# A change to a kernel

A Trainium2 kernel in raw Bass. Each change is traced through the code before it is run; then its result is given, and at the end why.

## The inputs

From the reference program:

~~~python
kernel_name = 'mk_adj_preln_d2_adj_256_c91f43'
~~~

The reference program's inputs, by name, type and shape:

~~~text
x: float32 [16, 1024, 256]
adj: int32 [16, 1024, 1024]
L0_gnn_a_0: float32 [256, 1]
L0_gnn_a_1: float32 [256, 1]
L0_gnn_a_2: float32 [256, 1]
L0_gnn_a_3: float32 [256, 1]
L1_gnn_W: float32 [4, 256, 64]
L1_gnn_a_src: float32 [4, 5, 64]
L1_gnn_a_dst: float32 [4, 5, 64]
L1_gnn_bias: float32 [4, 64]
L1_gnn_ln_gamma: float32 [4, 64]
L1_gnn_ln_beta: float32 [4, 64]
~~~

## The kernel

This version passes the check below. Parts that the changes do not touch are left out, as marked.

~~~python
from contextlib import ExitStack
from itertools import count
import concourse.bass as bass
from concourse import mybir
ALU = mybir.AluOpType
ACT = mybir.ActivationFunctionType
F32 = mybir.dt.float32
F32R = mybir.dt.float32r
BF16 = mybir.dt.bfloat16
I32 = mybir.dt.int32
U8 = mybir.dt.uint8
U32 = mybir.dt.uint32
AX_X = mybir.AxisListType.X
P = 128
B, N, D = 16, 1024, 256
R = N // P
C = D // P
K0 = 4
H, E, T1 = 4, 64, 5
HT = H * T1
WN = D + 2 * HT
WF = D + 2 * H
LN_EPS = 1e-5
HEAD_EPS = 1e-6
SLOPE0, SLOPE1 = 0.2, 0.01
NEG0, NEG1 = -9000000000000000.0, -1000000000.0
BIG = 2.0 ** 90
SPREAD = 40.0
CAP = 44.0
UNITS = R * H
Q_RING = 4
ADJ_RING = 2
TINY = 2.0 ** -100
LIMIT = 2.0 ** 80
HI_LO = ("hi", "lo")
PRODUCTS = ((0, 0), (1, 0), (0, 1))
UNIT_PLAN = [(0, 0)] * 4 + [(0, 8), (4, 4), (4, 4), (4, 0)]
END_PLAN = (2, 2)
class Steps:
    def __init__(self, eng, sem, start=0):
        self.eng, self.sem, self.start, self.n = eng, sem, start, 0
    def did(self, ins):
        ins.then_inc(self.sem, 1)
        self.n += 1
    def settle(self):
        self.eng.wait_ge(self.sem, self.start + self.n)
def constants(nc, ctx, ins):
    sb = lambda name, shape, dt: ctx.enter_context(nc.sbuf_tensor(name, shape, dt))
    sem = lambda name: ctx.enter_context(nc.semaphore(name))
# ... lines 50 to 63 left out
    with ExitStack() as own:
        tb = lambda name, shape, dt: own.enter_context(nc.sbuf_tensor(name, shape, dt))
        pb = lambda name, shape: own.enter_context(nc.psum_tensor(name, shape, F32))
        sm = lambda name: own.enter_context(nc.semaphore(name))
# ... lines 68 to 81 left out
        def _(sp):
            for h in range(H):
                sp.dma_start(wa[:, :, h * E:(h + 1) * E],
                             ins["L1_gnn_W"][h].rearrange("(c p) e -> p c e", p=P)).then_inc(w_in, 16)
            for k_, name in enumerate(["L0_gnn_a_0", "L0_gnn_a_1", "L0_gnn_a_2", "L0_gnn_a_3"]):
                sp.dma_start(aT[:, :, k_:k_ + 1],
                             ins[name].rearrange("(c p) o -> p c o", p=P),
                             allow_slow_non_contiguous=True).then_inc(w_in, 16)
            sp.wait_ge(w_in, 16 * (H + K0))
        @block.scalar
        def _(act):
            for i, name in enumerate(["L1_gnn_a_src", "L1_gnn_a_dst"]):
                act.dma_start(attn_rows[i * HT:(i + 1) * HT, :],
                              ins[name].rearrange("h t e -> (h t) e")).then_inc(attn_in, 16)
            for i, name in enumerate(["L1_gnn_bias", "L1_gnn_ln_gamma", "L1_gnn_ln_beta"]):
                act.dma_start(rows[:, i, :], ins[name].rearrange("(o h) e -> o (h e)", o=1)).then_inc(rows_in, 16)
            act.wait_ge(rows_in, 48)
# ... lines 99 to 157 left out
def general_path(nc, k, ins, out, flag):
    x, adj = ins["x"], ins["adj"]
    ident, aT, wa, bgb, eps = (k[n] for n in ("ident", "aT", "wa", "bgb", "eps"))
    with ExitStack() as ctx:
        sb = lambda name, shape, dt: ctx.enter_context(nc.sbuf_tensor("g_" + name, shape, dt))
        pb = lambda name, shape: ctx.enter_context(nc.psum_tensor("g_" + name, shape, F32))
        sem = lambda name: ctx.enter_context(nc.semaphore("g_" + name))
# ... lines 165 to 175 left out
        S = sb("S", [P, N], F32)
# ... lines 177 to 212 left out
        def stand(signal, value):
            nc.vector.wait_ge(signal, value)
            nc.vector.memset(idle[:], 0.0)
        def guarded(eng, body):
            if flag is None:
                body()
            else:
                need = eng.value_load(flag, min_val=0, max_val=1)
                with eng.If(need > 0):
                    body()
        @block.sync
        def _(sp):
            def body():
                with sp.Fori(0, B) as b:
                    sp.wait_ge(out_stored, b * (16 * R) + 1)
                    sp.dma_start(xs[:], x[b, :, :].rearrange("(r p) d -> p r d", p=P)).then_inc(x_in, 16)
                    for layer in range(2):
                        with sp.Fori(0, R) as t:
                            sp.wait_ge(masked, b * (2 * R) + layer * R + t + 1)
                            sp.dma_start(adj_t[:], adj[b, bass.ts(t, P), :]).then_inc(adj_in, 16)
                            if layer:
                                sp.wait_ge(out_ready, b * R + t + 1)
                                sp.dma_start(out[b, bass.ts(t, P), :], ot[:]).then_inc(out_stored, 16)
                sp.wait_ge(out_stored, 16 * R * B + 1)
            guarded(sp, body)
        @block.gpsimd
        def _(pool):
            def body():
                pool.memset(sel[:], 0.0).then_inc(sel_zero, 1)
                pool.wait_ge(sel_zero, 1)
                pool.affine_select(out=sel[:], in_=sel[:], compare_op=ALU.not_equal, fill=1.0, base=-HT,
                                   pattern=[[-1, HT], [0, P]], channel_multiplier=1).then_inc(sel_ready, 1)
            guarded(pool, body)
        @block.tensor
        def _(pe):
            def transpose_h(n):
                pe.wait_ge(h_ready, n)
                for r in range(R):
                    for c in range(C):
                        last = pe.transpose(ps_e[:, 2 * c + r // 4, (r % 4) * P:(r % 4 + 1) * P],
                                            hs[:, r, c * P:(c + 1) * P], ident[:])
                last.then_inc(hT_psum, 1)
            def transpose_p():
                for j in range(R):
                    last = pe.transpose(ps_t[:, j // 4, (j % 4) * P:(j % 4 + 1) * P],
                                        probs[:, j * P:(j + 1) * P], ident[:])
                return last
# ... lines 260 to 320 left out
            def norm(n):
                act.wait_ge(stats_ready, n)
                act.activation(sd[:], mv[:, :, 1], ACT.Sqrt, bias=eps[:, 0:1]).then_inc(sd_ready, 1)
                act.wait_ge(norm_ready, n)
                for r in range(R):
                    last = act.activation(hs[:, r, :], xs[:, r, :], ACT.Relu,
                                          bias=shift[:, r:r + 1], scale=rstd[:, r:r + 1])
                last.then_inc(h_ready, 1)
# ... lines 329 to 490 left out
def need(eng, signal, value):
    if not isinstance(value, int) or value > 0:
        eng.wait_ge(signal, value)
def plain_path(nc, k, ins, out, flag):
# ... lines 495 to 497 left out
    with ExitStack() as ctx:
        sb = lambda name, shape, dt=F32: ctx.enter_context(nc.sbuf_tensor("f_" + name, shape, dt))
        pb = lambda name, shape, dt=F32: ctx.enter_context(nc.psum_tensor("f_" + name, shape, dt))
# ... lines 501 to 550 left out
        S = {n: ctx.enter_context(nc.semaphore("f_" + n)) for n in (
            "ptlo_ready hlo_ready hlo2_ready hhi_ready "
            "x_in adj0_in adj1_in out_stored "
            "e_ready mt_psum pt_psum o_ready hT_psum h1T_psum pj_ready ut_psum ub_psum unit_done head_psum "
            "pos_ready mt_ready p_ready pt_ready h0_ready h1_ready hT_ready h1T_ready hw_ready ex_ready ut_ready ub_ready nT_ready "
            "t_ready x1_ready x1_step ln1_step st0_ready st1_ready sh0_ready sh1_ready ahT_ready ends_ready arg_ready parts_ready "
            "q_ready head_step head_done y_ready hvar_ready yn_ready tail_step arg_step ln_step worst_ready good_step "
# ... lines 558 to 560 left out
        def passes(eng, one_pass):
            one_pass(0, 0, True, False, False, True)
            one_pass(1, 1, True, True, False, True)
            last = B - 2 if B % 2 == 0 else B - 1
            if last > 2:
                with eng.Fori(2, last, 2) as g:
                    one_pass(g, 0, True, True, True, True)
                    one_pass(g + 1, 1, True, True, True, True)
            for g in range(max(last, 2), B + 2):
                one_pass(g, g % 2, g < B, g <= B, True, g + 1 < B)
        @block.sync
        def _(sp):
            def load_x(g, p):
                need(sp, S["xb_ready"], g - 1)
                need(sp, S["h1_ready"], g - 1)
                sp.dma_start(xs[p][:], x[g, :, :].rearrange("(r p) d -> p r d", p=P)).then_inc(S["x_in"], 16)
            def one_pass(g, p, do0, do1, do2, more):
                for r in range(R):
                    n = g * R + r
                    if do0:
                        need(sp, S["off_ready"], n - ADJ_RING + 1)
                        sp.dma_start(adj_t[r % ADJ_RING][:], adj[g, r * P:(r + 1) * P, :]).then_inc(S[f"adj{r % ADJ_RING}_in"], 16)
                    if r == 6 and more:
                        load_x(g + 1, 1 - p)
                    if r == 6 and do2:
                        need(sp, S["out_ready"], g - 1)
                        sp.dma_start(out[g - 2, :, :].rearrange("(r p) d -> p r d", p=P), y[:]).then_inc(S["out_stored"], 16)
# ... lines 588 to 591 left out
        def _(pe):
            def turn_h(g, p, c):
                if c == 0:
                    need(pe, S["h0_ready"], g + 1)
                    need(pe, S["t_ready"], g * R)
                else:
                    need(pe, S["ahT_ready"], g * 2 * C + 2)
                for r in range(R):
                    last = pe.transpose(e_ps[:, r // 4, (r % 4) * P:(r % 4 + 1) * P], hf[:, r, c * P:(c + 1) * P], ident[:])
                last.then_inc(S["hT_psum"], 1)
            def turn_mask(g, r, turned_u):
                n = g * R + r
                need(pe, S["off_ready"], n + 1)
                need(pe, S["mt_ready"], n)
                need(pe, S["ut_ready"], turned_u)
                for j in range(R):
                    last = pe.transpose(m_ps[:, j * P:(j + 1) * P], off[r % ADJ_RING][:, j * P:(j + 1) * P], identb[:])
                last.then_inc(S["mt_psum"], 1)
# ... lines 610 to 627 left out
            def turn_p(m, r, heads, spread_):
                need(pe, S["p_ready"], m + 1)
                need(pe, S["ptlo_ready"], m)
                need(pe, S["head_done"], heads)
                need(pe, S["ub_ready"], spread_)
                for j in range(R):
                    last = pe.transpose(t_ps[:, j // 4, (j % 4) * P:(j % 4 + 1) * P], ps[r % 2][:, j * P:(j + 1) * P], ident[:])
                last.then_inc(S["pt_psum"], 1)
# ... lines 636 to 642 left out
                        need(pe, S["hlo_ready"], g + 1)
                        need(pe, S["hlo2_ready"], g + 1)
                    for j in range(R):
                        last = pe.matmul(o_ps[:, 0:D], pT[a][:, j, :], hs[b][:, j, :],
                                         start=(i == 0 and j == 0), stop=(i == 2 and j == R - 1))
                last.then_inc(S["o_ready"], 1)
            def turn_h1(g, c):
                if c == 0:
                    need(pe, S["h1_ready"], g + 1)
                    need(pe, S["nT_ready"], g * H)
                else:
                    need(pe, S["h1T_ready"], g * C + 1)
                for r in range(R):
                    last = pe.transpose(n_ps[:, r // 4, (r % 4) * P:(r % 4 + 1) * P], h1[:, r, c * P:(c + 1) * P], ident[:])
                last.then_inc(S["h1T_psum"], 1)
            def project(g):
                need(pe, S["h1T_ready"], g * C + C)
                for r in range(R):
                    if r >= 2:
                        need(pe, S["hw_ready"], g * R + r - 1)
                    for c in range(C):
                        last = pe.matmul(n_ps[:, r % 2, 0:WF], h1T[:, c, r * P:(r + 1) * P], wf[:, c, :],
                                         start=(c == 0), stop=(c == C - 1))
                    last.then_inc(S["pj_ready"], 1)
            def turn_u(g, n):
                need(pe, S["mt_ready"], n)
                need(pe, S["parts_ready"], g + 1)
                for r in range(R):
                    last = pe.transpose(m_ps[0:3 * H, r * P:(r + 1) * P], parts[:, r, :, :].rearrange("p k h -> p (k h)"), identb[:])
                last.then_inc(S["ut_psum"], 1)
            def spread_u(g, m, h):
                if h == 0:
                    need(pe, S["ut_ready"], g + 1)
                    need(pe, S["hw_ready"], g * R + R)
                if h == 1:
                    need(pe, S["ptlo_ready"], m)
                if h == 2:
                    need(pe, S["t_ready"], min(m + 1, B * R) if isinstance(m, int) else m + 1)
                if h == 3:
                    need(pe, S["ub_ready"], g * H + 2)
                for half_ in range(2):
                    last = pe.matmul(spread_in[h][:, half_, :], pick[:, h, :], uT[:, half_ * 512:(half_ + 1) * 512],
                                     start=True, stop=True)
                last.then_inc(S["ub_psum"], 1)
            def unit(g, u):
                h, j = u // R, u % R
                need(pe, S["q_ready"], g * UNITS + u + 1)
                if u == 0:
                    need(pe, S["hb_ready"], g + 1)
                    need(pe, S["ub_ready"], g * H + 1)
                if j == 0:
                    need(pe, S["nT_ready"], g * H + h)
                for half_ in range(2):
                    last = pe.matmul(n_ps[0:E + 1, half_, :], hb[:, j, h, :], qs[u % Q_RING][:, half_ * 512:(half_ + 1) * 512],
                                     start=(j == 0), stop=(j == R - 1))
                last.then_inc(S["unit_done"], 1)
            def turn_head(g, h, m):
                need(pe, S["nT_ready"], g * H + h + 1)
                need(pe, S["ptlo_ready"], m)
                for i in range(R):
                    last = pe.transpose(num()[:, i // 4, i % 4, :], nT[:, i * P:(i + 1) * P], ident[0:E + 1, 0:E + 1])
                last.then_inc(S["head_psum"], 1)
            def one_pass(g, p, do0, do1, do2, more):
                todo = list(range(UNITS)) if do1 else []
                def units(count_):
                    for _ in range(count_ if todo else 0):
                        unit(g - 1, todo.pop(0))
                for r in range(R):
                    n = g * R + r
                    m = n if do0 or (do1 and r == 0) else B * R
                    before = (do0 and r > 0) or (do1 and r == 0)
                    heads = (g - 1) * H - 1 if r == 0 else (g - 1) * H + max(r - 5, 0)
                    if do0 and r != 4:
                        turn_mask(g, r, g if r > 4 else g - 1)
                    if before:
                        turn_p(n - 1, r - 1 if r else R - 1, heads, (g - 1) * H if r < 5 else g * H)
                    if do1 and r == 4:
                        turn_u(g - 1, n if do0 else B * R)
                    if do0:
                        scores(g, p, r)
                    if do0 and r == 4:
                        turn_mask(g, r, g)
                    if do1 and r == 4:
                        spread_u(g - 1, m, 0)
                        spread_u(g - 1, m, 1)
                    if r == 0 and do2:
                        turn_head(g - 2, H - 1, m)
                    if do1:
                        if r == 2:
                            turn_h1(g - 1, 0)
                        if r == 3:
                            project(g - 1)
                        if r >= 5:
                            turn_head(g - 1, r - 5, m)
                    units(UNIT_PLAN[r][0])
                    if before:
                        sum0(n - 1, g if r else g - 1)
                    if do1 and r == 2:
                        turn_h1(g - 1, 1)
                    if do1 and r == 4:
                        spread_u(g - 1, m, 2)
                        spread_u(g - 1, m, 3)
                    units(UNIT_PLAN[r][1])
                for c in range(C):
                    if more:
                        turn_h(g + 1, 1 - p, c)
                    units(END_PLAN[c])
                assert not todo
            turn_h(0, 0, 0)
            turn_h(0, 0, 1)
            passes(pe, one_pass)
        @block.scalar
        def _(act):
            def norm(g, xt, ht, shift_sig, done, rstd, shift, out_free, free_value, rows):
                if 0 in rows:
                    need(act, shift_sig, g + 1)
                    need(act, out_free, free_value)
                for r in rows:
                    last = act.activation(ht[:, r, :], xt[:, r, :], ACT.Relu, bias=shift[:, r:r + 1], scale=rstd[:, r:r + 1])
                if R - 1 in rows:
                    last.then_inc(done, 1)
            def norm0(g, p, rows):
                if 0 in rows:
                    need(act, S["hlo_ready"], g)
                    need(act, S["hlo2_ready"], g)
                norm(g, xs[p], hf, S["sh0_ready"], S["h0_ready"], rstd0, shift0, S["hT_psum"], g * C, rows)
            def split_h(g):
                need(act, S["o_ready"], g * R)
                act.activation(hs[0][:].rearrange("p r d -> p (r d)"), hf[:].rearrange("p r d -> p (r d)"), ACT.Copy)\
                    .then_inc(S["hhi_ready"], 1)
            def norm1(g, p, rows):
                if 0 in rows:
                    need(act, S["q_ready"], g * UNITS)
                norm(g, xs[p], h1, S["sh1_ready"], S["h1_ready"], rstd1, shift1, S["h1T_psum"], g * C, rows)
            def copy_hT(g, c):
                need(act, S["hT_psum"], g * C + c + 1)
                for half_ in range(2):
                    cols = slice(half_ * 512, (half_ + 1) * 512)
                    act.activation(hT[0][:, c, cols], e_ps[:, half_, :], ACT.Copy)
                    act.activation(ahT[0][:, c, cols], e_ps[:, half_, :], ACT.Copy, scale=aT[:, c, 0:1]).then_inc(S["hT_ready"], 1)
            def positive(n):
                need(act, S["e_ready"], n + 1)
                need(act, S["t_ready"], n)
                act.activation(pos[:], flat(e_ps[:]), ACT.Relu, scale=4.0).then_inc(S["pos_ready"], 1)
            def copy_pT(m):
                need(act, S["pt_psum"], m + 1)
                need(act, S["o_ready"], m)
                act.activation(pT[0][:].rearrange("p j i -> p (j i)"), flat(t_ps[:]), ACT.Copy).then_inc(S["pt_ready"], 1)
            def copy_mT(g, p, r):
                need(act, S["mt_psum"], g * R + r + 1)
                if r == 0:
                    need(act, S["q_ready"], (g - 1) * UNITS)
                act.activation(mT[p][:, :, r * P:(r + 1) * P], m_ps[:].rearrange("p (j i) -> p j i", j=R), ACT.Identity,
                               bias=one[:], scale=1.0 / BIG).then_inc(S["mt_ready"], 1)
            def exponent(n, r):
                need(act, S["t_ready"], n + 1)
                need(act, S["x1_ready"], n - 1)
                act.activation(ps[r % 2][:], ps[r % 2][:], ACT.Exp, bias=nm[:, r:r + 1], scale=-1.0,
                               accum_out=rs[r % 2][:]).then_inc(S["p_ready"], 1)
            def copy_h1T(g, c):
                need(act, S["h1T_psum"], g * C + c + 1)
                act.activation(h1T[:, c, :], flat(n_ps[:]), ACT.Copy).then_inc(S["h1T_ready"], 1)
            def copy_hw(g, rows):
                if 0 in rows:
                    need(act, S["y_ready"], g)
                    need(act, S["hbias_ready"], g)
                for r in rows:
                    need(act, S["pj_ready"], g * R + r + 1)
                    act.activation(hw[:, r, :], n_ps[:, r % 2, 0:WF], ACT.Copy).then_inc(S["hw_ready"], 1)
            def factors(g):
                need(act, S["arg_ready"], g + 1)
                need(act, S["unit_done"], g * UNITS)
                act.activation(U[:], argc[:], ACT.Exp).then_inc(S["ex_ready"], 1)
                act.activation(hb[:, :, :, E], argb[:], ACT.Exp).then_inc(S["ex_ready"], 1)
                act.activation(V[:], argb[:], ACT.Exp, scale=-(1.0 - SLOPE1)).then_inc(S["ex_ready"], 1)
            def copy_uT(g):
                need(act, S["ut_psum"], g + 1)
                act.activation(uT[:], m_ps[0:3 * H, :], ACT.Copy).then_inc(S["ut_ready"], 1)
            def copy_u(g, h):
                if h == 0:
                    need(act, S["q_ready"], g * UNITS)
                need(act, S["ub_psum"], g * H + h + 1)
                act.activation(ub[h], flat(spread_in[h][:]), ACT.Copy).then_inc(S["ub_ready"], 1)
            def copy_head(g, h):
                need(act, S["unit_done"], g * UNITS + (h + 1) * R)
                need(act, S["head_psum"], g * H + h)
                act.activation(nT[:], flat(n_ps[0:E + 1]), ACT.Copy).then_inc(S["nT_ready"], 1)
            def one_pass(g, p, do0, do1, do2, more):
                for r in range(R):
                    n = g * R + r
                    if do0 and r == 1:
                        split_h(g)
                    if (do0 and r > 0) or (do1 and r == 0):
                        copy_pT(n - 1)
                    if more and r == 6:
                        norm0(g + 1, 1 - p, range(0, 5))
                    if do1 and r == 4:
                        copy_uT(g - 1)
                    if do0 and r != 4:
                        copy_mT(g, p, r)
                    if do1 and r == 1:
                        norm1(g - 1, 1 - p, range(0, 2))
                    if do0:
                        positive(n)
                    if do0 and r == 4:
                        copy_mT(g, p, r)
                    if do1 and r == 1:
                        norm1(g - 1, 1 - p, range(2, 4))
                    if more and r == 6:
                        norm0(g + 1, 1 - p, range(5, R))
                    if do1 and r == 2:
                        copy_h1T(g - 1, 0)
                    if do1 and r == 3:
                        copy_hw(g - 1, range(2))
                    if do1 and r == 4:
                        for h in range(H):
                            copy_u(g - 1, h)
                    if do0:
                        exponent(n, r)
                    if do1 and r == 1:
                        norm1(g - 1, 1 - p, range(4, R))
                    if do1 and r == 2:
                        copy_h1T(g - 1, 1)
                    if do1 and r == 3:
                        copy_hw(g - 1, range(2, R))
                        factors(g - 1)
                    if do1 and 4 <= r < 7:
                        copy_head(g - 1, r - 4)
                if more:
                    copy_hT(g + 1, 0)
                    copy_hT(g + 1, 1)
                if do1:
                    copy_head(g - 1, H - 1)
            norm0(0, 0, range(R))
            copy_hT(0, 0)
            copy_hT(0, 1)
            passes(act, one_pass)
        @block.vector
        def _(dve):
            def stand(signal, value):
                if isinstance(value, int):
                    need(dve, signal, value)
                else:
                    dve.wait_ge(signal, value)
                    dve.memset(idle[:, bass.ts(next(turns) % 16, 1)], 0.0)
            def aggregate(mvx, stx, st_sig, step, value):
                stand(step, value)
                for r in range(R):
                    last = dve.bn_aggr(mvx[:, r, :], stx[:, r, :])
                last.then_inc(st_sig, 1)
            def shifted(g, mvx, rstd, shift, rstd_sig, sh_sig):
                need(dve, rstd_sig, g + 1)
                dve.scalar_tensor_tensor(shift[:], mvx[:, :, 0], -1.0, rstd[:], ALU.mult, ALU.mult).then_inc(sh_sig, 1)
            def stats0_(g, p):
                need(dve, S["x_in"], g * 16 + 16)
                need(dve, S["h0_ready"], g)
                for r in range(R):
                    last = dve.bn_stats(stats0[:, r, :], xs[p][:, r, :])
                last.then_inc(S["ln_step"], 1)
                aggregate(mv0, stats0, S["st0_ready"], S["ln_step"], g + 1)
            def scale_hT(g, c):
                for half_ in range(2):
                    cols = slice(half_ * 512, (half_ + 1) * 512)
                    need(dve, S["hT_ready"], (g * C + c) * 2 + half_ + 1)
                    dve.tensor_tensor(hT[1][:, c, cols], e_ps[:, half_, :], hT[0][:, c, cols], ALU.subtract)
                    dve.scalar_tensor_tensor(ahT[1][:, c, cols], e_ps[:, half_, :], aT[:, c, 0:1], ahT[0][:, c, cols],
                                             ALU.mult, ALU.subtract).then_inc(S["ahT_ready"], 1)
            def rest_of_p(m):
                need(dve, S["pt_ready"], m + 1)
                dve.tensor_tensor(pT[1][:].rearrange("p j i -> p (j i)"), flat(t_ps[:]),
                                  pT[0][:].rearrange("p j i -> p (j i)"), ALU.subtract).then_inc(S["ptlo_ready"], 1)
            def rest_of_h(g):
                need(dve, S["hhi_ready"], g + 1)
                dve.tensor_tensor(hs[1][:, 0:4, :], hf[:, 0:4, :], hs[0][:, 0:4, :], ALU.subtract).then_inc(S["hlo_ready"], 1)
            def leaky(n, r):
                need(dve, S["pt_psum"], n - 1)
                stand(S["pos_ready"], n + 1)
                dve.tensor_tensor_reduce(ps[r % 2][:], flat(e_ps[:]), pos[:], -SLOPE0, 3.0e38, ALU.add, ALU.min,
                                         nm[:, r:r + 1]).then_inc(S["t_ready"], 1)
            def add0(m, p, r):
                need(dve, S["p_ready"], m + 1)
                dve.reciprocal(rinv[:], rs[r % 2][:]).then_inc(S["x1_step"], 1)
                need(dve, S["o_ready"], m + 1)
                need(dve, S["x1_step"], m + 1)
                dve.scalar_tensor_tensor(xs[p][:, r, :], o_ps[:, 0:D], rinv[:], xs[p][:, r, :], ALU.mult, ALU.add)\
                    .then_inc(S["x1_ready"], 1)
                need(dve, S["x1_ready"], m + 1)
                dve.bn_stats(stats1[:, r, :], xs[p][:, r, :]).then_inc(S["ln1_step"], 1)
            def arguments(g):
                need(dve, S["hw_ready"], g * R + R)
                d = hw[:, :, D + H:WF]
                dve.tensor_reduce(ends[:, 0:H], d.rearrange("p r h -> p h r"), AX_X, ALU.max)
                dve.tensor_reduce(ends[:, H:2 * H], d.rearrange("p r h -> p h r"), AX_X, ALU.min, negate=True).then_inc(S["ends_ready"], 1)
                need(dve, S["all_ready"], g + 1)
                top = all_ends[:, 0:H].unsqueeze(1).broadcast_to([P, R, H])
                dve.tensor_tensor(spread[:, bass.ds(g, 1), :].rearrange("p o h -> p (o h)"), all_ends[:, 0:H], all_ends[:, H:2 * H], ALU.add)\
                    .then_inc(S["good_step"], 1)
                dve.tensor_tensor(argd[:], d, top, ALU.subtract)
                dve.tensor_tensor(argu[:], hw[:, :, D:D + H], top, ALU.add).then_inc(S["arg_step"], 1)
                need(dve, S["arg_step"], g * 5 + 1)
                dve.tensor_scalar(argb[:], argd[:], -CAP, None, ALU.max)
                dve.tensor_scalar(argc[:], argu[:], 1.0 - SLOPE1, CAP, ALU.mult, ALU.min).then_inc(S["arg_ready"], 1)
            def split_u(g):
                need(dve, S["ex_ready"], g * 3 + 3)
                dve.tensor_copy(parts[:, :, 0, :], U[:]).then_inc(S["arg_step"], 1)
                need(dve, S["arg_step"], g * 5 + 2)
                dve.tensor_tensor(rest[:, 0], U[:], parts[:, :, 0, :], ALU.subtract).then_inc(S["arg_step"], 1)
                need(dve, S["arg_step"], g * 5 + 3)
                dve.tensor_copy(parts[:, :, 1, :], rest[:, 0]).then_inc(S["arg_step"], 1)
                need(dve, S["arg_step"], g * 5 + 4)
                dve.tensor_tensor(rest[:, 1], rest[:, 0], parts[:, :, 1, :], ALU.subtract).then_inc(S["arg_step"], 1)
                need(dve, S["arg_step"], g * 5 + 5)
                dve.tensor_copy(parts[:, :, 2, :], rest[:, 1]).then_inc(S["parts_ready"], 1)
            def weigh(g, p, u):
                h, j = u // R, u % R
                if j == 0:
                    need(dve, S["ub_ready"], g * H + h + 1)
                if u == 0:
                    need(dve, S["mt_ready"], g * R + R)
                need(dve, S["unit_done"], g * UNITS + u - Q_RING + 1)
                dve.scalar_tensor_tensor(qs[u % Q_RING][:], ub[h], V[:, j, h:h + 1], mT[p][:, j, :], ALU.max, ALU.mult)\
                    .then_inc(S["q_ready"], 1)
            def head(g, h):
                need(dve, S["head_psum"], g * H + h + 1)
                dve.tensor_scalar(nsum[:].rearrange("p (a r) -> p a r", a=2), num()[:, :, :, E], TINY, None, ALU.max)\
                    .then_inc(S["head_step"], 1)
                need(dve, S["head_step"], (g * H + h) * 2 + 1)
                dve.reciprocal(ninv[:], nsum[:]).then_inc(S["head_step"], 1)
                if h == 0:
                    need(dve, S["out_stored"], g * 16)
                need(dve, S["head_step"], (g * H + h) * 2 + 2)
                dve.tensor_tensor(y[:, :, h * E:(h + 1) * E].rearrange("p (a r) e -> p a r e", a=2), num()[:, :, :, 0:E],
                                  ninv[:].rearrange("p (a r) -> p a r", a=2).unsqueeze(3).broadcast_to([P, 2, 4, E]), ALU.mult)\
                    .then_inc(S["head_done"], 1)
            def add1(g):
                need(dve, S["head_done"], g * H + H)
                dve.scalar_tensor_tensor(y[:], y[:], 0.0, hw[:, :, 0:D], ALU.max, ALU.add).then_inc(S["y_ready"], 1)
            def tail_stats(g, rows):
                if 0 in rows:
                    need(dve, S["y_ready"], g + 1)
                for i in range(rows[0] * H, (rows[-1] + 1) * H):
                    last = dve.bn_stats(hst[:, i, :], y[:, i // H, (i % H) * E:(i % H + 1) * E])
                if R - 1 in rows:
                    last.then_inc(S["tail_step"], 1)
            def tail_variance(g):
                need(dve, S["tail_step"], g * 4 + 1)
                dve.tensor_tensor(hsum[:], hst[:, :, 1], hst[:, :, 4], ALU.add)
                dve.tensor_tensor(hdif[:], hst[:, :, 1], hst[:, :, 4], ALU.subtract)
                dve.tensor_tensor(hm2[:], hst[:, :, 2], hst[:, :, 5], ALU.add).then_inc(S["tail_step"], 1)
                need(dve, S["tail_step"], g * 4 + 2)
                dve.scalar_tensor_tensor(hsq[:], hdif[:], 0.25, hdif[:], ALU.mult, ALU.mult).then_inc(S["tail_step"], 1)
                need(dve, S["tail_step"], g * 4 + 3)
                dve.scalar_tensor_tensor(hvar[:], hm2[:], 1.0 / E, hsq[:], ALU.mult, ALU.add).then_inc(S["hvar_ready"], 1)
            wide = lambda a: a[:].unsqueeze(2).broadcast_to([P, R * H, E])
            ye = y[:].rearrange("p r (h e) -> p (r h) e", h=H)
            def tail_centre(g):
                dve.scalar_tensor_tensor(ye, wide(hsum), -0.5, ye, ALU.mult, ALU.add).then_inc(S["tail_step"], 1)
            def tail_norm(g):
                need(dve, S["hrstd_ready"], g + 1)
                need(dve, S["tail_step"], g * 4 + 4)
                dve.tensor_tensor(ye, ye, wide(hrstd), ALU.mult).then_inc(S["yn_ready"], 1)
            def one_pass(g, p, do0, do1, do2, more):
                todo = list(range(UNITS)) if do1 else []
                def units(count_):
                    for _ in range(count_ if todo else 0):
                        weigh(g - 1, 1 - p, todo.pop(0))
                for r in range(R):
                    n = g * R + r
                    if (do0 and r > 2) or (do1 and r == 0):
                        rest_of_p(n - 1)
                    units(UNIT_PLAN[r][0])
                    if do0:
                        leaky(n, r)
                    if do1 and r >= 5:
                        head(g - 1, r - 5)
                    if do2 and r == 0:
                        head(g - 2, H - 1)
                    ahead = min(UNIT_PLAN[r][1], Q_RING) if r < R - 1 else len(todo)
                    units(ahead)
                    if do1 and r == 3:
                        arguments(g - 1)
                        split_u(g - 1)
                    if (do0 and r > 0) or (do1 and r == 0):
                        add0(n - 1, p if r else 1 - p, r - 1 if r else R - 1)
                    if do1 and r == 0:
                        need(dve, S["h1_ready"], g - 1)
                        aggregate(mv1, stats1, S["st1_ready"], S["ln1_step"], g * R)
                    if do0 and r == 0:
                        rest_of_h(g)
                        rest_of_p(n)
                    if do2 and r == 0:
                        add1(g - 2)
                    if do1 and r == 0:
                        shifted(g - 1, mv1, rstd1, shift1, S["rstd1_ready"], S["sh1_ready"])
                    if do2 and r == 0:
                        tail_stats(g - 2, range(0, 2))
                    if do2 and r == 1:
                        tail_stats(g - 2, range(2, 4))
                    if do0 and r == 1:
                        rest_of_p(n)
                    if do2 and r == 1:
                        tail_stats(g - 2, range(4, R))
                        tail_variance(g - 2)
                    if do2 and r == 2:
                        tail_centre(g - 2)
                    if do2 and r == 2:
                        tail_norm(g - 2)
                    if r == 5 and more:
                        stats0_(g + 1, 1 - p)
                    units(UNIT_PLAN[r][1] - ahead if r < R - 1 else 0)
                    if r == 5 and more:
                        shifted(g + 1, mv0, rstd0, shift0, S["rstd0_ready"], S["sh0_ready"])
                if do0:
                    stand(S["t_ready"], g * R + R)
                    dve.tensor_reduce(worst[:, bass.ds(g, 1)], nm[:], AX_X, ALU.max, apply_absolute_value=True)\
                        .then_inc(S["worst_ready"], 1)
                for c in range(C):
                    if more:
                        scale_hT(g + 1, c)
            stats0_(0, 0)
            shifted(0, mv0, rstd0, shift0, S["rstd0_ready"], S["sh0_ready"])
            scale_hT(0, 0)
            scale_hT(0, 1)
            passes(dve, one_pass)
            dve.wait_ge(S["worst_ready"], B)
            dve.wait_ge(S["good_step"], B)
            dve.tensor_scalar(good[:, 0:B], worst[:], LIMIT, None, ALU.is_lt)
            dve.tensor_scalar(good[:, B:], spread[:].rearrange("p g h -> p (g h)"), SPREAD, None, ALU.is_le).then_inc(S["good_step"], 1)
            dve.wait_ge(S["good_step"], B + 1)
            dve.tensor_reduce(bad[:, 0:1], good[:], AX_X, ALU.min).then_inc(S["good_step"], 1)
            dve.wait_ge(S["good_step"], B + 2)
            dve.tensor_scalar(bad[:, 0:1], bad[:, 0:1], -1.0, 1.0, ALU.mult, ALU.add).then_inc(S["good_step"], 1)
            dve.wait_ge(S["bad_ready"], 1)
            dve.tensor_copy(flag, bad[0:1, 1:2])
        @block.gpsimd
        def _(pool):
            def stand(signal, value):
                if isinstance(value, int):
                    need(pool, signal, value)
                else:
                    pool.wait_ge(signal, value)
                    pool.tensor_tensor(idle_p[:, bass.ts(next(turns) % 16, 1)], one[:], one[:], ALU.add)
            def inverse_root(g, var, eps_col, signal, ve, ve_ready, out_, ready, n):
                need(pool, signal, g + 1)
                pool.tensor_tensor(ve[:], var, eps[:, eps_col:eps_col + 1].broadcast_to([P, n]), ALU.add).then_inc(ve_ready, 1)
                need(pool, ve_ready, g + 1)
                pool.tensor_tensor(out_[:], ve[:], half[:, 0:n], ALU.pow).then_inc(ready, 1)
            def root0(g):
                inverse_root(g, mv0[:, :, 1], 0, S["st0_ready"], var0, S["var0_ready"], rstd0, S["rstd0_ready"], R)
            def missing(n, g, r):
                need(pool, S["e_ready"], n - ADJ_RING + 1)
                need(pool, S["mt_psum"], n - ADJ_RING + 1)
                stand(S[f"adj{r % ADJ_RING}_in"], g * (16 * R // ADJ_RING) + (r // ADJ_RING + 1) * 16)
                pool.tensor_scalar(off[r % ADJ_RING][:], adj_t[r % ADJ_RING][:].bitcast(U32), BIG, -BIG, ALU.mult, ALU.add)\
                    .then_inc(S["off_ready"], 1)
            by_head = lambda a: a.rearrange("p r (h e) -> p r h e", h=H)
            over_rows = lambda i: bgb[:, i, :].unsqueeze(1).broadcast_to([P, R, D])
            def ends_all(g):
                stand(S["ends_ready"], g + 1)
                pool.partition_all_reduce(all_ends[:], ends[:], P, bass.bass_isa.ReduceOp.max).then_inc(S["all_ready"], 1)
            def add_bias(g):
                need(pool, S["unit_done"], g * UNITS)
                need(pool, S["hw_ready"], g * R + R)
                pool.tensor_tensor(hb[:, :, :, 0:E], by_head(hw[:, :, 0:D]), by_head(over_rows(0)), ALU.add).then_inc(S["hbias_ready"], 1)
            def weigh_h(g):
                need(pool, S["ex_ready"], g * 3 + 2)
                need(pool, S["hbias_ready"], g + 1)
                pool.tensor_tensor(hb[:, :, :, 0:E], hb[:, :, :, 0:E], hb[:, :, :, E:E + 1].broadcast_to([P, R, H, E]), ALU.mult)\
                    .then_inc(S["hb_ready"], 1)
            def residual(g, p):
                need(pool, S["out_ready"], g)
                need(pool, S["x1_ready"], g * R + R)
                pool.tensor_tensor(xb[:], xs[p][:], over_rows(2), ALU.add).then_inc(S["xb_ready"], 1)
            def tail_gamma(g):
                need(pool, S["yn_ready"], g + 1)
                pool.tensor_tensor(y[:], y[:], over_rows(1), ALU.mult).then_inc(S["yg_ready"], 1)
            def tail_add(g):
                need(pool, S["yg_ready"], g + 1)
                need(pool, S["xb_ready"], g + 1)
                pool.tensor_tensor(y[:], y[:], xb[:], ALU.add).then_inc(S["out_ready"], 1)
            def one_pass(g, p, do0, do1, do2, more):
                for r in range(R):
                    n = g * R + r
                    if do0 and (r + 1 < R or more):
                        missing(n + 1, g if r + 1 < R else g + 1, (r + 1) % R)
                    if do1 and r == 0:
                        inverse_root(g - 1, mv1[:, :, 1], 0, S["st1_ready"], var1, S["var1_ready"], rstd1, S["rstd1_ready"], R)
                    if do0 and r == 0:
                        need(pool, S["hhi_ready"], g + 1)
                        pool.tensor_tensor(hs[1][:, 4:R, :], hf[:, 4:R, :], hs[0][:, 4:R, :], ALU.subtract).then_inc(S["hlo2_ready"], 1)
                    if do2 and r == 2:
                        inverse_root(g - 2, hvar[:], 1, S["hvar_ready"], hve, S["hve_ready"], hrstd, S["hrstd_ready"], R * H)
                    if do2 and r == 3:
                        tail_gamma(g - 2)
                        tail_add(g - 2)
                    if do1 and r == 3:
                        ends_all(g - 1)
                        add_bias(g - 1)
                        weigh_h(g - 1)
                    if do1 and r == 5:
                        residual(g - 1, 1 - p)
                    if more and r == 5:
                        root0(g + 1)
            root0(0)
            missing(0, 0, 0)
            passes(pool, one_pass)
            pool.wait_ge(S["good_step"], B + 3)
            pool.partition_all_reduce(bad[:, 1:2], bad[:, 0:1], P, bass.bass_isa.ReduceOp.max).then_inc(S["bad_ready"], 1)
def program(nc, ins, out):
    with ExitStack() as ctx:
        k = constants(nc, ctx, ins)
        flag = ctx.enter_context(nc.sbuf_tensor("flag", [1, 1], I32))[:]
        plain_path(nc, k, ins, out, flag)
        general_path(nc, k, ins, out, flag)
_INS = ["x", "adj", "L0_gnn_a_0", "L0_gnn_a_1", "L0_gnn_a_2", "L0_gnn_a_3", "L1_gnn_W", "L1_gnn_a_src",
        "L1_gnn_a_dst", "L1_gnn_bias", "L1_gnn_ln_gamma", "L1_gnn_ln_beta"]
def kernel(**inputs):
    import numpy as _np
    import concourse.bacc as _bacc
    from concourse import mybir as _mybir
    from concourse.bass_utils import run_bass_kernel_spmd as _run
    nc = _bacc.Bacc("TRN2", target_bir_lowering=False, num_devices=1)
    arrays, aps = {}, {}
    for name in _INS:
        a = _np.ascontiguousarray(inputs[name])
        arrays[f"in_{name}"] = a
        aps[name] = nc.dram_tensor(f"in_{name}", a.shape, _mybir.dt.from_np(a.dtype), kind="ExternalInput").ap()
    out = nc.dram_tensor("out_0", (B, N, D), F32, kind="ExternalOutput").ap()
    program(nc, aps, out)
    r = _run(nc, [arrays], core_ids=[0])
    return r.results[0]["out_0"]
~~~

## The check

Each version is built for the chip and then run in the instruction-level simulator with its race detector on. The run must end, and the outputs must be finite and agree with the reference within bounds. A version can fail by a data race, a semaphore race, a deadlock, NaN or inf, wrong values, a read of memory that it has not written, or a refusal by the build. The simulator fills memory that was never written with NaN and refuses most reads of bytes that still belong to an earlier tile.

## Change 1, to the kernel above

~~~diff
--- before.py
+++ after.py
@@ -840,14 +840,12 @@
                         copy_uT(g - 1)
                     if do0 and r != 4:
                         copy_mT(g, p, r)
-                    if do1 and r == 1:
-                        norm1(g - 1, 1 - p, range(0, 2))
                     if do0:
                         positive(n)
                     if do0 and r == 4:
                         copy_mT(g, p, r)
                     if do1 and r == 1:
-                        norm1(g - 1, 1 - p, range(2, 4))
+                        norm1(g - 1, 1 - p, range(0, 2))
                     if more and r == 6:
                         norm0(g + 1, 1 - p, range(5, R))
                     if do1 and r == 2:
@@ -860,7 +858,7 @@
                     if do0:
                         exponent(n, r)
                     if do1 and r == 1:
-                        norm1(g - 1, 1 - p, range(4, R))
+                        norm1(g - 1, 1 - p, range(2, R))
                     if do1 and r == 2:
                         copy_h1T(g - 1, 1)
                     if do1 and r == 3:
@@ -1017,6 +1015,12 @@
                         head(g - 1, r - 5)
                     if do2 and r == 0:
                         head(g - 2, H - 1)
+                    if do2 and r == 1:
+                        add1(g - 2)
+                    if do2 and r == 2:
+                        tail_stats(g - 2, range(4, R))
+                    if do2 and r == 3:
+                        tail_norm(g - 2)
                     ahead = min(UNIT_PLAN[r][1], Q_RING) if r < R - 1 else len(todo)
                     units(ahead)
                     if do1 and r == 3:
@@ -1025,28 +1029,19 @@
                     if (do0 and r > 0) or (do1 and r == 0):
                         add0(n - 1, p if r else 1 - p, r - 1 if r else R - 1)
                     if do1 and r == 0:
-                        need(dve, S["h1_ready"], g - 1)
                         aggregate(mv1, stats1, S["st1_ready"], S["ln1_step"], g * R)
                     if do0 and r == 0:
                         rest_of_h(g)
                         rest_of_p(n)
-                    if do2 and r == 0:
-                        add1(g - 2)
                     if do1 and r == 0:
                         shifted(g - 1, mv1, rstd1, shift1, S["rstd1_ready"], S["sh1_ready"])
-                    if do2 and r == 0:
-                        tail_stats(g - 2, range(0, 2))
                     if do2 and r == 1:
-                        tail_stats(g - 2, range(2, 4))
+                        tail_stats(g - 2, range(0, 4))
                     if do0 and r == 1:
                         rest_of_p(n)
-                    if do2 and r == 1:
-                        tail_stats(g - 2, range(4, R))
+                    if do2 and r == 2:
                         tail_variance(g - 2)
-                    if do2 and r == 2:
                         tail_centre(g - 2)
-                    if do2 and r == 2:
-                        tail_norm(g - 2)
                     if r == 5 and more:
                         stats0_(g + 1, 1 - p)
                     units(UNIT_PLAN[r][1] - ahead if r < R - 1 else 0)
@@ -1134,12 +1129,13 @@
                         inverse_root(g - 2, hvar[:], 1, S["hvar_ready"], hve, S["hve_ready"], hrstd, S["hrstd_ready"], R * H)
                     if do2 and r == 3:
                         tail_gamma(g - 2)
-                        tail_add(g - 2)
                     if do1 and r == 3:
                         ends_all(g - 1)
                         add_bias(g - 1)
                         weigh_h(g - 1)
-                    if do1 and r == 5:
+                    if do2 and r == 4:
+                        tail_add(g - 2)
+                    if do1 and r == 4:
                         residual(g - 1, 1 - p)
                     if more and r == 5:
                         root0(g + 1)
~~~

### Trace

1. The hunks in order.
   - ACT `one_pass`, r == 1: `norm1(g - 1)` was cut as rows 0-1 before `positive`, 2-3 after it, 4-7 after `exponent`. It becomes rows 0-1 after `positive` and 2-7 after `exponent`. It touches `xs`, `h1`, `rstd1`, `shift1`, `h1_ready`.
   - DVE: `add1(g - 2)` goes from r 0 to r 1; `tail_stats` rows 0-3 run late in r 1 and rows 4-7 early in r 2; `tail_variance` moves to r 2, `tail_centre` stays there, and `tail_norm` moves to r 3 after `leaky`. Touched: `y`, `hw`, `hst`, `hsum`, `hvar`, `hrstd`, `tail_step`.
   - DVE: `need(dve, S["h1_ready"], g - 1)` before `aggregate(mv1, ...)` is removed.
   - Pool: `tail_add(g - 2)` goes from r 3 to r 4, `residual(g - 1)` from r 5 to r 4. Touched: `y`, `xb`, `xs`, `out_ready`, `xb_ready`.

2. ACT split. `range(0, 2)` contains row 0, so the waits on `sh1_ready` and `h1T_psum` still run, as does `need(act, S["q_ready"], ...)`. `range(2, R)` contains row 7, so `h1_ready` still rises once per graph, on the last row. All rows 0 to 7 are covered. For g = B, `positive` and `exponent` are skipped and the two parts run back to back.

3. Can the later `norm1` block its own inputs? Between the parts stands `exponent(8g+1)`, which waits `t_ready` 8g+2 and `x1_ready` 8g. The first comes from `leaky` in DVE r 1; the second from `add0(8g-1)` in DVE r 0. Neither, nor what stands before it on DVE, waits for `h1_ready` of g-1. The takers of `h1_ready` = g are `turn_h1(g - 1, 0)` on PE at r 2 and `load_x` on SP at r 6, both later. No cycle.

4. The removed wait. What did it protect? At pass g, DVE rewrites `mv1`, Pool then rewrites `rstd1`, and `shifted(g - 1)` rewrites `shift1`. ACT's `norm1(g - 2)`, in pass g-1, reads `rstd1` and `shift1`.
   - Another chain is needed. In pass g-1, r 3, DVE runs `arguments(g - 2)`, which waits `need(dve, S["hw_ready"], g * R + R)` with g-2 in place of g. `copy_hw` waits `pj_ready`; `project` waits `h1T_ready`; `copy_h1T` waits `h1T_psum`; `turn_h1(g - 2, 0)` waits `h1_ready` = g-1. So when DVE has passed `arguments(g - 2)`, `norm1(g - 2)` has signalled.
   - With numbers: pass 2 rewrites for graph 1. The old wait was `h1_ready` >= 1. In pass 1 DVE already waited `hw_ready` >= 8, reachable only after `h1_ready` = 1. A middle pass, g = 8: `hw_ready` >= 56 was seen in pass 7, which implies `h1_ready` = 7. The last, g = 16: `hw_ready` >= 120 implies 15. In pass 1 the old wait was for 0 and was not emitted.
   - Pool's `rstd1` write follows `st1_ready` from DVE, so it inherits the order. No write of `shift1` or `rstd1` is left free.

5. `mv1` itself. Pool's read in `inverse_root(g - 2)` is followed by `var1_ready`, then `rstd1_ready` = g-1, for which `shifted(g - 2)` waits on DVE. The other reader is that same `shifted`, whose `sh1_ready` = g-1 `norm1(g - 2)` awaits, hence inside the chain of step 4. RAW on `stats1` keeps `stand(step, value)` with `ln1_step` >= g*8. The overwrite is ordered.

6. `add1(g - 2)` at r 1 reads `y` and `hw[:, :, 0:D]`. Head 3 of g-2 is written at r 0, and `need(dve, S["head_done"], g * H + H)` still stands. Might `copy_hw(g - 1)` overwrite `hw` first? It runs in ACT r 3 and waits `need(act, S["y_ready"], g)` with its g being g-1, which only `add1(g - 2)` supplies. That also cannot stall DVE: `arguments(g - 1)`, the first DVE waiter on that `hw`, is in r 3, after `add1`.

7. Tail counts for graph q = g-2, q = 0: `y_ready` 1 from `add1`; rows 0-3 wait for it; rows 4-7 at r 2 give `tail_step` 1; `tail_variance` waits 1, makes 2, waits 2, makes 3, waits 3, gives `hvar_ready` 1; `tail_centre` makes 4; `tail_norm` waits 4 and `hrstd_ready` 1. The order of increments is unchanged, so each threshold is met by the same instruction. `hst` is complete before the variance reads it, since `bn_stats` of row 7 carries the increment on DVE's strict FIFO and all eight rows precede. `tail_centre` overwrites `y` only after `tail_step` 1, so after all statistics. At q = 13, thresholds are 53 to 56, the same pattern.

8. Deadlock round the later tail. Pool r 2 blocks in `inverse_root(g - 2)` for `hvar_ready`, now behind `add0(8g+1)` in DVE r 2. That needs `p_ready` 8g+2 and `o_ready` 8g+2, thus `sum0(8g+1)` in PE r 2. Before it PE needs `off_ready` 8g+3 for `turn_mask`, which is `missing(8g+2)` at Pool r 1, already issued. `turn_h1(g - 1, 0)` needs `h1_ready` g, from ACT r 1, and `nT_ready` (g-1)*4, from the end of ACT's preceding pass. No circle.
   - Pool r 3 then blocks in `tail_gamma` for `tail_norm`, behind `rest_of_p(8g+2)` and `leaky(8g+3)`. PE r 3's `turn_mask` needs `off_ready` 8g+4, from `missing(8g+3)`, issued in Pool r 2 ahead of the root.
   - `arguments(g - 1)` waits for `all_ready`, issued by Pool after `tail_gamma`; `tail_norm` stands earlier in the same DVE r 3. The bodies of `scores` and `sum0` are partly left out; their own waits are not changed.

9. Pool at r 4. `tail_add(g - 2)` precedes `residual(g - 1)` in the code. Is `xb` overwritten before `tail_add` reads it? `residual(g - 1)` waits `need(pool, S["out_ready"], g)` with argument g-1, and `tail_add(g - 2)` raises exactly that value on completion. GpSimd's cores are not ordered by program order across instructions, as the Trainium skill's GPSIMD Engine Reference warns, and this wait covers it. `x1_ready` >= 8g was reached by DVE in r 0. In pass 1, `out_ready` 0 needs no wait and `x1_ready` is 8.

10. SP and the `y` reuse. SP's r 6 needs `off_ready` 8g+5 (`missing(8g+4)`, Pool r 3, before `tail_gamma`), then `xb_ready` g and `out_ready` g-1, both Pool r 4. Before them Pool's r 4 `missing(8g+5)` needs SP's r 5 load and `e_ready`, `mt_psum` 8g+4, from PE r 3. DVE `head(g - 1, 0)` at r 5 waits `out_stored` (g-1)*16, from that store. `weigh_h` needs `ex_ready` from ACT r 3, after `arguments` in DVE r 3. All precede DVE r 5, so the loop is open. The store comes after `tail_add`, so `y` is complete.

11. Last passes. g = 16: `do0` false, `do1` and `do2` true; tail of 14 and `residual(15)` run in order. g = 17: only `do2`; `add1(15)`, statistics, norm, gamma at r 3, add at r 4, store at r 6. `out_ready` 16 is reached. No shape, operand or allocation changes, so no build rule is newly met.

12. Weighing. The riskiest change is the dropped `h1_ready` wait before `rstd1` and `shift1` are rewritten; `need(dve, S["hw_ready"], g * R + R)` in `arguments` of the preceding pass closes it by transitivity. The Pool swap on `xb` is closed by the `out_ready` wait in `residual`. No fault was found; the remaining doubt lies in the omitted bodies. The forecast is a pass.

Verdict before the run: it passes the check (chance of passing: 92 in 100).

### Result

The version passed the check.

## Why change 1 passed

A near version deadlocked:

~~~text
DeadlockException: Deadlock detected!
simulate(): machine quiescent with 24 timeline(s) still parked — deadlock:
  core 0 I-1505: parked on SemWait { wait: SyncWait { sync_type: semaphore, id: 109, ant_name: Some("f_ptlo_ready"), wait_mode: sem_ge_imm, wait_value: Some(14), wait_reg: None }, receive_overhead_ns: 29 }
  core 0 I-195: parked on SemWait { wait: SyncWait { sync_type: semaphore, id: 172, ant_name: Some("f_xb_ready"), wait_mode: sem_ge_imm, wait_value: Some(1), wait_reg: None }, receive_overhead_ns: 0 }
[cut]
~~~

From that version to this one:

~~~diff
--- before.py
+++ after.py
@@ -1136,8 +1136,8 @@
                     if do2 and r == 4:
                         tail_add(g - 2)
+                    if do1 and r == 4:
+                        residual(g - 1, 1 - p)
                     if more and r == 5:
                         root0(g + 1)
-                    if do1 and r == 5:
-                        residual(g - 1, 1 - p)
             root0(0)
             missing(0, 0, 0)
~~~

The easiest place to break was Pool's `residual(g - 1, 1 - p)` relative to `root0(g + 1)`. SP's `load_x(g + 1, 1 - p)` waits for `xb_ready` to reach g, which `residual(g - 1)` supplies. Its `x_in` increment releases DVE's `stats0_(g + 1)` in r 5, and that raises the `st0_ready` for which `root0(g + 1)` waits. The code therefore requires `residual` ahead of `root0` on Pool's queue. This version has it in r 4, before `root0` in r 5; its `out_ready` wait for g-1 is met by the preceding `tail_add(g - 2)`.

The near version put `residual` after `root0` in r 5. Pool then waits in `root0(2)` of pass 1, DVE waits for `x_in`, and SP waits for `xb_ready`. The message shows that last wait: `f_xb_ready` at value 1, which is g = 1 in `load_x(2, 0)`. The PE wait, `f_ptlo_ready` at 14, is downstream: `rest_of_p(13)` would raise it in DVE r 6, but DVE stands in r 5. It is likely `turn_head(0, 1, 14)`, which comes before `turn_p(14)` with the same value. The Pool and DVE entries are not in the printed part of the message. The kernel before the change also put `residual` ahead of `root0`, both in r 5.

On a chip. No chip run of this version is shown, and a pass in the simulator leaves that open.

The trace in hindsight. The forecast was right; Recounted: step 4's 8, 56 and 120 for `hw_ready`, step 7's 53 to 56, step 8's 8g+2 to 8g+4 and step 9's `out_ready` value of g-1 all agree with the code. Step 10 comes closest to the deciding point, putting `xb_ready` g and `out_ready` g-1 at "both Pool r 4". It never follows `load_x` through `x_in`, `stats0_` and `st0_ready` to `root0`, the circle in the near version. Step 12 instead names the dropped `h1_ready` wait as riskiest; step 4's chain closes that soundly. The doubt about `scores` and `sum0` in step 8 is settled for this run by the pass.

To carry over. When a block that signals is moved along one engine's queue, follow its semaphore through the other engines back to that queue, and check that no wait on that path stands before the block, as `root0` did before `residual`.
